# Expert feed-forward phase: interleaving the next chunk's row transposes and evacuations with the down projection, and trimming work on partly filled last chunks

A Trainium2 kernel in raw Bass, reviewed for correctness before it was run.

## The reference

~~~python
import numpy as np
import jax
import jax.numpy as jnp
def _softmax(x, axis=-1):
    return jax.nn.softmax(x, axis=axis)
def _gelu(x):
    return jax.nn.gelu(x, approximate=True)
def _silu(x):
    return jax.nn.silu(x)
def _sigmoid(x):
    return jax.nn.sigmoid(x)
def _layernorm(x, axis=-1, eps=1e-05):
    m = jnp.mean(x, axis=axis, keepdims=True)
    v = jnp.var(x, axis=axis, keepdims=True)
    return (x - m) / jnp.sqrt(v + eps)
def _scatter_add(tgt, idx, src, axis=0):
    return tgt.at[idx].add(src)
def _segment_sum(src, seg, n):
    return jax.ops.segment_sum(src, seg, n)
kernel_name = 'mk_decoder_preln_d1_seqx_r2_042e71'
def setup_inputs(seed: int=0):
    np.random.seed(seed)
    _w = jnp.asarray
    def _rec_inputs():
        import jax
        import jax.numpy as jnp
        _rk = jax.random.key(seed)
        x = 7.22e-05 + 1 * jax.random.normal(jax.random.fold_in(_rk, 1), (2, 2048, 512), jnp.float32)
        _lenS = 2048 - jax.random.randint(jax.random.fold_in(_rk, 7), (2,), 0, max(1, 2048 // 4) + 1, jnp.int32)
        _lenS2 = 77 - jax.random.randint(jax.random.fold_in(_rk, 8), (2,), 0, max(1, 77 // 4) + 1, jnp.int32)
        _ctx_1024P = jax.random.normal(jax.random.fold_in(_rk, 11), (2, 16, 512), jnp.float32)
        _ctx_1024c = jax.random.dirichlet(jax.random.fold_in(_rk, 511), 0.3 * jnp.ones((16,), jnp.float32), (2, 77))
        _ctx_1024t = jnp.einsum('bsk,bkd->bsd', _ctx_1024c, _ctx_1024P)
        _ctx_1024t = _ctx_1024t * jax.lax.rsqrt(jnp.mean(jnp.square(_ctx_1024t)) + 1e-12) * 0.953939
        ctx_1024 = 4.13588e-05 + 0.999923 * (_ctx_1024t + 0.3 * jax.random.normal(jax.random.fold_in(_rk, 611), (2, 77, 512), jnp.float32))
        _validS = jnp.arange(2048)[None, :] < _lenS[:, None]
        _validS2 = jnp.arange(77)[None, :] < _lenS2[:, None]
        _causal = jnp.tril(jnp.ones((2048, 2048), dtype=bool))
        mask_BxS2_bk0 = jnp.logical_not(jnp.broadcast_to(_validS2[:, :], (2, 77)))
        return (x, ctx_1024, mask_BxS2_bk0)
    x, ctx_1024, mask_BxS2_bk0 = _rec_inputs()
    def _L0_attn_setup():
        import jax, jax.numpy as jnp
        import numpy as np
        EPS = 1e-06
        def _feature_map(x):
            return jax.nn.elu(x) + 1.0
        key = jax.random.key(seed)
        ks = jax.random.split(key, 4)
        B, L, C = (4, 4096, 512)
        s = 1.0 / np.sqrt(C)
        x = jax.random.normal(ks[0], (B, L, C), dtype=jnp.float32)
        Wq = jax.random.normal(ks[1], (C, C), dtype=jnp.float32) * s
        Wk = jax.random.normal(ks[2], (C, C), dtype=jnp.float32) * s
        Wv = jax.random.normal(ks[3], (C, C), dtype=jnp.float32) * s
        bq = jnp.zeros((C,), jnp.float32)
        bk = jnp.zeros((C,), jnp.float32)
        bv = jnp.zeros((C,), jnp.float32)
        return {'x': x, 'Wq': Wq, 'bq': bq, 'Wk': Wk, 'bk': bk, 'Wv': Wv, 'bv': bv}
    _L0_attn_all = _L0_attn_setup()
    _L0_attn_in = {k: v for k, v in _L0_attn_all.items() if k in ('Wq', 'bq', 'Wk', 'bk', 'Wv', 'bv')}
    del _L0_attn_all
    def _L0_xattn_setup():
        import math
        import jax, jax.numpy as jnp
        import numpy as np
        HIDDEN = 512
        NUM_HEADS = 16
        HEAD_DIM = HIDDEN // NUM_HEADS
        B, S = (4, 1024)
        def _layer_norm_scores(x, eps=1e-08):
            mean = jnp.mean(x, axis=-1, keepdims=True)
            sigma = jnp.std(x, axis=-1, keepdims=True, ddof=1)
            return (x - mean) / (sigma + eps)
        key = jax.random.key(seed)
        ks = jax.random.split(key, 10)
        sc_in = 1.0 / math.sqrt(HIDDEN)
        inp = {'query': jax.random.normal(ks[0], (B, S, HIDDEN), jnp.float32), 'key': jax.random.normal(ks[1], (B, S, HIDDEN), jnp.float32), 'value': jax.random.normal(ks[2], (B, S, HIDDEN), jnp.float32), 'mask': jax.random.randint(ks[3], (B, S), 0, 2).astype(bool), 'Wq': jax.random.normal(ks[4], (HIDDEN, HEAD_DIM), jnp.float32) * sc_in, 'bq': jnp.zeros((HEAD_DIM,), jnp.float32), 'Wk': jax.random.normal(ks[5], (HIDDEN, HEAD_DIM), jnp.float32) * sc_in, 'bk': jnp.zeros((HEAD_DIM,), jnp.float32), 'Wv': jax.random.normal(ks[6], (HIDDEN, HEAD_DIM), jnp.float32) * sc_in, 'bv': jnp.zeros((HEAD_DIM,), jnp.float32), 'Wout': jax.random.normal(ks[7], (HIDDEN, HIDDEN), jnp.float32) * sc_in, 'bout': jnp.zeros((HIDDEN,), jnp.float32), 'seq_mask': 0}
        return inp
    _L0_xattn_all = _L0_xattn_setup()
    _L0_xattn_in = {k: v for k, v in _L0_xattn_all.items() if k in ('Wq', 'bq', 'Wk', 'bk', 'Wv', 'bv', 'Wout', 'bout')}
    del _L0_xattn_all
    def _L0_ffn_setup():
        import jax, jax.numpy as jnp
        import numpy as np
        B, C, D = (2, 1024, 512)
        I = 1024
        E, K = (8, 2)
        CF = 1.25
        key = jax.random.key(seed)
        k1, k2, k3, k4 = jax.random.split(key, 4)
        scale = 0.02
        return {'hidden_states': jax.random.normal(k1, (B, C, D), jnp.float32), 'Wg': jax.random.normal(k2, (E, D), jnp.float32) * scale, 'W1': jax.random.normal(k3, (E, D, 2 * I), jnp.float32) * scale, 'W2': jax.random.normal(k4, (E, I, D), jnp.float32) * scale}
    _L0_ffn_all = _L0_ffn_setup()
    _L0_ffn_in = {k: v for k, v in _L0_ffn_all.items() if k in ('Wg', 'W1', 'W2')}
    del _L0_ffn_all
    return {'x': x, 'ctx_1024': ctx_1024, 'mask_BxS2_bk0': mask_BxS2_bk0, 'L0_attn_Wq': _L0_attn_in['Wq'], 'L0_attn_bq': _L0_attn_in['bq'], 'L0_attn_Wk': _L0_attn_in['Wk'], 'L0_attn_bk': _L0_attn_in['bk'], 'L0_attn_Wv': _L0_attn_in['Wv'], 'L0_attn_bv': _L0_attn_in['bv'], 'L0_xattn_Wq': _L0_xattn_in['Wq'], 'L0_xattn_bq': _L0_xattn_in['bq'], 'L0_xattn_Wk': _L0_xattn_in['Wk'], 'L0_xattn_bk': _L0_xattn_in['bk'], 'L0_xattn_Wv': _L0_xattn_in['Wv'], 'L0_xattn_bv': _L0_xattn_in['bv'], 'L0_xattn_Wout': _L0_xattn_in['Wout'], 'L0_xattn_bout': _L0_xattn_in['bout'], 'L0_ffn_Wg': _L0_ffn_in['Wg'], 'L0_ffn_W1': _L0_ffn_in['W1'], 'L0_ffn_W2': _L0_ffn_in['W2']}
def reference(x, ctx_1024, mask_BxS2_bk0, L0_attn_Wq, L0_attn_bq, L0_attn_Wk, L0_attn_bk, L0_attn_Wv, L0_attn_bv, L0_xattn_Wq, L0_xattn_bq, L0_xattn_Wk, L0_xattn_bk, L0_xattn_Wv, L0_xattn_bv, L0_xattn_Wout, L0_xattn_bout, L0_ffn_Wg, L0_ffn_W1, L0_ffn_W2):
    import jax
    import jax.numpy as jnp
    def _L0_attn_ref(x, Wq, bq, Wk, bk, Wv, bv):
        import jax, jax.numpy as jnp
        import numpy as np
        EPS = 1e-06
        def _feature_map(x):
            return jax.nn.elu(x) + 1.0
        B, L, C = x.shape
        H = 8
        D = C // H
        q = x @ Wq + bq
        k = x @ Wk + bk
        v = x @ Wv + bv
        q = q.reshape(B, L, H, D)
        k = k.reshape(B, L, H, D)
        v = v.reshape(B, L, H, D)
        Q = _feature_map(q)
        K = _feature_map(k)
        v_len = jnp.asarray(L, v.dtype)
        v_scaled = v / v_len
        KV = jnp.einsum('nshd,nshv->nhdv', K, v_scaled)
        Z = 1.0 / (jnp.einsum('nlhd,nhd->nlh', Q, K.sum(axis=1)) + EPS)
        out = jnp.einsum('nlhd,nhdv,nlh->nlhv', Q, KV, Z) * v_len
        return out.reshape(B, L, C)
    def _L0_xattn_ref(query, key, value, mask, Wq, bq, Wk, bk, Wv, bv, Wout, bout, seq_mask):
        import math
        import jax, jax.numpy as jnp
        import numpy as np
        HIDDEN = 512
        NUM_HEADS = 16
        HEAD_DIM = HIDDEN // NUM_HEADS
        B, S = (4, 1024)
        def _layer_norm_scores(x, eps=1e-08):
            mean = jnp.mean(x, axis=-1, keepdims=True)
            sigma = jnp.std(x, axis=-1, keepdims=True, ddof=1)
            return (x - mean) / (sigma + eps)
        q = query @ Wq + bq
        k = key @ Wk + bk
        v = value @ Wv + bv
        scores = jnp.einsum('bqd,bkd->bqk', q, k) / math.sqrt(HIDDEN)
        scores = _layer_norm_scores(scores)
        m = jnp.broadcast_to(mask[:, None, :], scores.shape)
        if seq_mask:
            tri = jnp.triu(jnp.ones(scores.shape[-2:], bool), k=1)
            m = m | tri[None]
        scores = scores + jnp.where(m, jnp.float32(-1e-32), jnp.float32(0.0))
        attn = jax.nn.softmax(scores, axis=-1)
        head = jnp.einsum('bqk,bkd->bqd', attn, v)
        attention = jnp.tile(head, (1, 1, NUM_HEADS))
        return attention @ Wout + bout
    def _L0_ffn_ref(hidden_states, Wg, W1, W2):
        import jax, jax.numpy as jnp
        import numpy as np
        B, C, D = (2, 1024, 512)
        I = 1024
        E, K = (8, 2)
        CF = 1.25
        Bx, Cx, d = hidden_states.shape
        N = Bx * Cx
        cap = int(N * K * CF / E)
        x = hidden_states.reshape(N, d)
        logits = x @ Wg.T
        top_v, top_i = jax.lax.top_k(logits, K)
        gates = jax.nn.softmax(top_v, axis=-1)
        flat_e = top_i.reshape(N * K)
        gates_f = gates.reshape(N * K)
        tok = jnp.repeat(jnp.arange(N), K)
        onehot = jax.nn.one_hot(flat_e, E, dtype=jnp.int32)
        pos = jnp.cumsum(onehot, axis=0) - 1
        pos_f = jnp.take_along_axis(pos, flat_e[:, None], axis=1)[:, 0]
        keep = pos_f < cap
        pos_safe = jnp.where(keep, pos_f, cap)
        exp_batches = jnp.zeros((E, cap, d), x.dtype).at[flat_e, pos_safe].set(x[tok], mode='drop')
        h = jnp.einsum('ecd,edf->ecf', exp_batches, W1)
        inp, gate = jnp.split(h, 2, axis=-1)
        h = jax.nn.gelu(inp, approximate=False) * gate
        exp_out = jnp.einsum('eci,eid->ecd', h, W2)
        gathered = exp_out[flat_e, jnp.minimum(pos_safe, cap - 1)]
        contrib = jnp.where(keep, gates_f, 0.0)[:, None] * gathered
        out = jax.ops.segment_sum(contrib, tok, num_segments=N)
        return out.reshape(Bx, Cx, d)
    x = x + _L0_attn_ref(_layernorm(x, axis=-1), L0_attn_Wq, L0_attn_bq, L0_attn_Wk, L0_attn_bk, L0_attn_Wv, L0_attn_bv)
    x = x + _L0_xattn_ref(_layernorm(x, axis=-1), ctx_1024, ctx_1024, mask_BxS2_bk0, L0_xattn_Wq, L0_xattn_bq, L0_xattn_Wk, L0_xattn_bk, L0_xattn_Wv, L0_xattn_bv, L0_xattn_Wout, L0_xattn_bout, 0)
    x = x + _L0_ffn_ref(_layernorm(x, axis=-1), L0_ffn_Wg, L0_ffn_W1, L0_ffn_W2)
    return x
_drawn_inputs = setup_inputs
def setup_inputs(seed=0):
    import zlib
    import numpy as np
    out = dict(_drawn_inputs(seed))
    spreads = {'L0_attn_bq': (0.0, 0.8),
     'L0_attn_bk': (0.0, 0.8),
     'L0_attn_bv': (0.0, 0.1),
     'L0_xattn_bq': (0.0, 0.336),
     'L0_xattn_bk': (0.0, 0.8),
     'L0_xattn_bv': (0.0, 0.1),
     'L0_xattn_bout': (0.0, 0.1)}
    factors = {'L0_attn_Wq': 8.0, 'L0_attn_Wk': 8.0, 'L0_attn_Wv': 2.812}
    for name, (base, spread) in spreads.items():
        noise = np.random.default_rng([zlib.crc32(name.encode()), seed]).standard_normal(out[name].shape)
        drawn = base * np.exp(spread * noise) if base else spread * noise
        out[name] = jnp.asarray(drawn.astype(out[name].dtype))
    for name, factor in factors.items():
        out[name] = (out[name] * factor).astype(out[name].dtype)
    return out
~~~

## The kernel before

This version passed the check below.

Parts that the change does not touch are left out, as marked.

~~~python
from contextlib import ExitStack
import concourse.bass as bass
from concourse import mybir
F32 = mybir.dt.float32
F32R = mybir.dt.float32r
BF16 = mybir.dt.bfloat16
U32 = mybir.dt.uint32
I32 = mybir.dt.int32
U8 = mybir.dt.uint8
ALU = mybir.AluOpType
ACT = mybir.ActivationFunctionType
AX = mybir.AxisListType
P = 128
D = 512
KC = D // P
NB, S = 2, 2048
N = NB * S
GT = 512
NG = S // GT
TI = GT // P
H, HD = 8, 64
PAIRS = H // 2
HW = HD + 1
PW = 2 * HW
CK, XH = 77, 32
PADW = 96
EX, TOPK, INNER = 8, 2, 1024
CAP = int(N * TOPK * 1.25 / EX)
ET = CAP // P
FJ = INNER // P
W1P, W2P = FJ, FJ // 2
WP = W1P + W2P
STG = 4
CHUNKS = [4, 4, 2]
SLOTS = EX * CAP
PHANTOM = CAP
TRASH = SLOTS + PHANTOM
TABLE = TRASH + N * TOPK
LN_EPS, Z_EPS, SIG_EPS = 1e-5, 1e-6, 1e-8
DVE_B, POOL_B = 112, 24
def decoder(nc, x, wq, wk, wv, bq, bk, bv, ctxT, xwqT, xbq, xwk, xbk, xwv4, xbv4, wout, bout,
            mask, wg, w1, w2, out):
    x3d = nc.dram_tensor("x3_rows", (N + P, D), F32, kind="Internal").ap()
    table = nc.dram_tensor("slot_table", (TABLE, 2), U32, kind="Internal").ap()
# ... lines 45 to 190 left out
    with ExitStack() as ctx:
        pg = ctx.enter_context(nc.psum_tensor("pg", [P, 4, 512], F32))
        pt = [ctx.enter_context(nc.psum_tensor(f"pt{i}", [P, 512], F32)) for i in range(2)]
        pj = [ctx.enter_context(nc.psum_tensor(f"pj{i}", [P, 512], F32)) for i in range(2)]
        def sem(name):
            return ctx.enter_context(nc.semaphore(name))
# ... lines 197 to 276 left out
        SETUP_LOADS = 17
# ... lines 278 to 287 left out
        def _(sp):
# ... lines 289 to 342 left out
            with sp.Fori(1, EX) as e:
                sp.wait_ge(s_etc, e)
                sp.dma_start(etab_next[:], table_t[:, bass.ds(e * ET, ET)]).then_inc(s_etab, 16)
                for s in range(WP):
                    sp.wait_ge(s_w_lo, e * WP + s - STG + 1)
                    if s < W1P:
                        src = w1[bass.ds(e, 1), s].rearrange("o p n -> (o p) n")
                    else:
                        src = w2[bass.ds(e, 1)].rearrange("o (q f p) n -> (o q) p f n",
                                                          q=W2P, p=P)[s - W1P]
                    sp.dma_start(dst(s), src).then_inc(s_wst[s % STG], 16)
            sp.wait_ge(s_etc, EX)
            sp.dma_start(etab_next[:], table_t[:, EX * ET:(EX + 1) * ET]).then_inc(s_etab, 16)
            tiles = sp.value_load(meta[0:1, 1, EX:EX + 1], min_val=0, max_val=EX * ET)
            wait_alone(sp, s_add, 16 * tiles)
        @block.gpsimd
        def _(pool):
# ... lines 360 to 389 left out
            with pool.Fori(0, NB) as b:
# ... lines 391 to 401 left out
                def k_sums(g):
                    for i in range(TI):
                        wait_alone(pool, s_fm, b * NG * 2 * TI + g * 2 * TI + i + 1)
                        if g == 0 and i == 0:
                            ins = p.tensor_copy(k_sum[:], kf[i % 2][:])
                        else:
                            wait_alone(pool, s_ks, b * NG * TI + g * TI + i)
                            ins = p.tensor_tensor(k_sum[:], k_sum[:], kf[i % 2][:], ALU.add)
# ... lines 410 to 436 left out
                assert n[0] == POOL_B, n[0]
            def gather(src_tab, t0, tiles):
                for i in range(tiles):
                    p.indirect_dma_start(
                        out=xg[:, i, :], out_offset=None, in_=x3d,
                        in_offset=bass.IndirectOffsetOnAxis(ap=src_tab[:, t0 + i, 0:1], axis=0)
                    ).then_inc(s_xg, 16)
            pool.wait_ge(s_meta, 1)
            pool.wait_ge(s_etab, 16)
            gather(etab_next, 0, CHUNKS[0])
            with pool.Fori(0, EX) as e:
                count = pool.value_load(meta[0:1, 0, bass.ds(e, 1)], min_val=0, max_val=CAP)
                tb = pool.value_load(meta[0:1, 1, bass.ds(e, 1)], min_val=0, max_val=EX * ET)
                wait_alone(pool, s_add, 16 * tb)
                wait_alone(pool, s_xg, 16 * tb + 16 * CHUNKS[0])
                p.tensor_copy(etab[:], etab_next[:]).then_inc(s_etc, 1)
                wait_alone(pool, s_etc, e + 1)
                def ahead(c, tiles, from_next):
                    wait_alone(pool, s_xet, tb + 4 * c + CHUNKS[c])
                    if from_next:
                        wait_alone(pool, s_etab, 16 * (e + 2))
                        gather(etab_next, 0, tiles)
                    else:
                        gather(etab, 4 * (c + 1), tiles)
                def add_rows(c):
                    for i in range(CHUNKS[c]):
                        t = 4 * c + i
                        wait_alone(pool, s_yev, tb + t + 1)
                        wait_alone(pool, s_add, 16 * (tb + t))
                        p.indirect_dma_start(
                            out=out, out_offset=bass.IndirectOffsetOnAxis(ap=etab[:, t, 0:1], axis=0),
                            in_=ost[i % 2][:], in_offset=None, compute_op=ALU.add).then_inc(s_add, 16)
                with pool.If(count > 4 * P):
                    ahead(0, CHUNKS[1], False)
                    add_rows(0)
                    with pool.If(count > 8 * P):
                        ahead(1, CHUNKS[2], False)
                        add_rows(1)
                        ahead(2, CHUNKS[0], True)
                        add_rows(2)
                    with pool.Else():
                        ahead(1, CHUNKS[0], True)
                        add_rows(1)
                with pool.Else():
                    ahead(0, CHUNKS[0], True)
                    add_rows(0)
        @block.scalar
        def _(act):
# ... lines 485 to 494 left out
            with act.Fori(0, NB) as b:
                JG = 2 * TI
# ... lines 497 to 500 left out
                def job(g, j):
                    n = b * NG * JG + g * JG + j
                    act.wait_ge(s_proj, n + 1)
                    if g or j >= 2:
                        act.wait_ge(s_fm, n - 1)
                    bias = 0.0 if j < TI else bq_c[:, j - TI:j - TI + 1]
                    a.activation(fe[j % 2][:], pj[j % 2][:], ACT.Exp, bias=bias)
                    a.activation(frl[j % 2][:], pj[j % 2][:], ACT.Relu, bias=bias).then_inc(s_feat, 1)
                def khi(g, i):
                    act.wait_ge(s_fm, b * NG * JG + g * JG + i + 1)
# ... lines 511 to 517 left out
                    for j in range(JG):
                        job(g, j)
                        if 1 <= j <= TI:
                            khi(g, j - 1)
                act.wait_ge(s_g, (b + 1) * NG)
                for c in range(2):
                    a.activation(gT[:, c, :], pg[:, c, :], ACT.Copy)
                act.wait_ge(s_krow, b + 1)
                a.activation(ksum_row[:], pj[0][0:1, :], ACT.Copy).then_inc(s_krev, 1)
                nt = [0]
                def turned(dst):
                    for k in range(KC):
                        nt[0] += 1
                        act.wait_ge(s_bt, b * (2 * KC + 1) * NG + nt[0])
                        a.activation(dst[:, k, :], pt[0][:], ACT.Copy).then_inc(s_btev, 1)
                for g in range(NG + 1):
                    if g < NG:
                        act.wait_ge(s_xn2, b * NG + g + 1)
                        turned(xT2)
                    if g >= 1:
                        turned(xT3)
                    if g < NG:
                        act.wait_ge(s_ex, b * NG + g + 1)
                        a.activation(sc[:], sc[:], ACT.Exp).then_inc(s_e, 1)
                    if g >= 1:
                        act.wait_ge(s_gd, b * NG + g)
                        a.activation(ge[:], gd[:], ACT.Exp).then_inc(s_ge, 1)
                    if g < NG:
                        nt[0] += 1
                        act.wait_ge(s_bt, b * (2 * KC + 1) * NG + nt[0])
                        a.activation(sT[:], pt[0][0:CK, :], ACT.Copy).then_inc(s_btev, 1)
                assert nt[0] == (2 * KC + 1) * NG
            act.wait_ge(s_meta, 1)
            def w_dst(s):
                return (w1_hi[:, s].rearrange("p k n -> p (k n)") if s < W1P else
                        w2_hi[:, 2 * (s - W1P):2 * (s - W1P) + 2].rearrange("p f n -> p (f n)"))
            def split(e, s, final):
                act.wait_ge(s_wst[s % STG], e * (16 * WP // STG) + 16 * (s // STG + 1))
                if final is not None and s < W1P:
                    act.wait_ge(s_h, final * FJ + s + 1)
                a.activation(w_dst(s), stage[s % STG][:], ACT.Copy).then_inc(s_w_hi, 1)
            def evac_x(first, tiles):
                for i in range(tiles):
                    act.wait_ge(s_xet, first + i + 1)
                    a.activation(xe_hi[:, :, i * P:(i + 1) * P],
                                 pt[i % 2][:].rearrange("p (k t) -> p k t", k=KC), ACT.Copy).then_inc(s_xehi, 1)
            evac_x(0, CHUNKS[0])
            for s in range(WP):
                split(0, s, None)
            with act.Fori(0, EX) as e:
                count = act.value_load(meta[0:1, 0, bass.ds(e, 1)], min_val=0, max_val=CAP)
                tb = act.value_load(meta[0:1, 1, bass.ds(e, 1)], min_val=0, max_val=EX * ET)
                ib = act.value_load(meta[0:1, 2, bass.ds(e, 1)], min_val=0, max_val=EX * 3)
                final = act.value_load(meta[0:1, 3, bass.ds(e + 1, 1)], min_val=0, max_val=EX * 3)
                ntb = act.value_load(meta[0:1, 1, bass.ds(e + 1, 1)], min_val=0, max_val=EX * ET)
                def jobs(c):
                    w = CHUNKS[c] * P
                    act.wait_ge(s_y, tb + 4 * c)
                    for j in range(FJ + 1):
                        if j < FJ:
                            act.wait_ge(s_h, (ib + c) * FJ + j + 1)
                            if j >= 2:
                                act.wait_ge(s_hp, (ib + c) * FJ + j - 1)
                            a.activation(gl[j % 2][:, 0:w], pg[:, j % 2, 0:w], ACT.Gelu).then_inc(s_gl, 1)
                        if j >= 1:
                            act.wait_ge(s_hp, (ib + c) * FJ + j)
                            a.activation(hg_hi[:, j - 1, 0:w], hp[(j - 1) % 2][:, 0:w],
                                         ACT.Copy).then_inc(s_hghi, 1)
                def outs(c, last):
                    per = W1P // CHUNKS[c]
                    for i in range(CHUNKS[c]):
                        t = 4 * c + i
                        if last:
                            with act.If(e < EX - 1):
                                for s in range(i * per, (i + 1) * per):
                                    split(e + 1, s, final)
                        act.wait_ge(s_y, tb + t + 1)
                        act.wait_ge(s_etc, e + 1)
                        if c or i >= 2:
                            act.wait_ge(s_add, 16 * (tb + t - 1))
                        a.activation(ost[i % 2][:], pj[i % 2][:], ACT.Copy,
                                     scale=etab[:, t, 1:2].bitcast(F32)).then_inc(s_yev, 1)
                jobs(0)
                with act.If(count > 4 * P):
                    evac_x(tb + 4, CHUNKS[1])
                    outs(0, False)
                    jobs(1)
                    with act.If(count > 8 * P):
                        evac_x(tb + 8, CHUNKS[2])
                        outs(1, False)
                        jobs(2)
                        evac_x(tb + 10, CHUNKS[0])
                        outs(2, True)
                    with act.Else():
                        evac_x(tb + 8, CHUNKS[0])
                        outs(1, True)
                with act.Else():
                    evac_x(tb + 4, CHUNKS[0])
                    outs(0, True)
                with act.If(e < EX - 1):
                    act.wait_ge(s_y, ntb)
                    for s in range(W1P, WP):
                        split(e + 1, s, final)
        @block.tensor
        def _(pe):
            def three(o, lh, ll, rh, rl, start, stop):
                nc.tensor.matmul(o, lh, rh, start=start, stop=False)
                nc.tensor.matmul(o, lh, rl, start=False, stop=False)
                return nc.tensor.matmul(o, ll, rh, start=False, stop=stop)
            mm = nc.tensor.matmul
            pe.wait_ge(s_setup_in, 16 * SETUP_LOADS)
            pe.wait_ge(s_const, 2)
            for k in range(KC):
                mm(pj[0][0:XH, 0:NB * CK], xwk_sb[:, k, :], ctx_sb[:, k, :], start=k == 0, stop=k == KC - 1)
            for k in range(KC):
                ins = mm(pj[1][:, 0:NB * CK], xwv_sb[:, k, :], ctx_sb[:, k, :], start=k == 0, stop=k == KC - 1)
            ins.then_inc(s_xset, 1)
            pe.wait_ge(s_xev, 1)
            for m in range(KC):
                mm(pt[m // 3][:, m % 3 * NB * CK:(m % 3 + 1) * NB * CK], xwqT_sb[:, m * P:(m + 1) * P], kT[:],
                   start=True, stop=True)
            mm(pt[1][:, NB * CK:2 * NB * CK], bq_b[:], kT[:], start=True, stop=True).then_inc(s_xset, 1)
            for b in range(NB):
                for r in range(KC):
                    mm(pg[0:CK, b, :], vT[:, b * CK:(b + 1) * CK], wout_sb[:, r, :], start=r == 0, stop=False)
                mm(pg[0:CK, b, :], ones[0:1, 0:CK], bout_sb[:], start=False, stop=True).then_inc(s_xset, 1)
            pe.wait_ge(s_xev, 3)
            pe.wait_ge(s_vpev, NB)
            pe.wait_ge(s_wlo, 3)
            pe.wait_ge(s_whi, 3)
            with pe.Fori(0, NB) as b:
                JG = 2 * TI
                def turn(g):
                    pe.wait_ge(s_xn, b * NG + g + 1)
                    for k in range(KC):
                        if g or k >= 2:
                            pe.wait_ge(s_tlo, b * NG * KC + g * KC + k - 1)
                        for i in range(TI):
                            ins = nc.tensor.transpose(pt[k % 2][:, i * P:(i + 1) * P],
                                                      xn[:, i, k * P:(k + 1) * P], ident[:])
                        ins.then_inc(s_t, 1)
                def project(g):
                    for j in range(JG):
# ... lines 661 to 663 left out
                        if g or j >= 2:
                            pe.wait_ge(s_feat, n - 1)
                        o = pj[j % 2][:]
                        if j < TI:
                            tk = slice(j * P, (j + 1) * P)
                            mm(o, ones_r[:], bk_hi[:], start=True, stop=False)
                            mm(o, ones_r[:], bk_lo[:], start=False, stop=False)
                            for k in range(KC):
                                ins = three(o, xT_hi[:, k, tk], xT_lo[:, k, tk], wk_hi[:, k, :], wk_lo[:, k, :],
                                            False, k == KC - 1)
                        else:
                            m = slice((j - TI) * P, (j - TI + 1) * P)
                            for k in range(KC):
                                ins = three(o, wq_hi[:, k, m], wq_lo[:, k, m], xT_hi[:, k, :], xT_lo[:, k, :],
                                            k == 0, k == KC - 1)
                        ins.then_inc(s_proj, 1)
                def gram(g):
                    pe.wait_ge(s_xnlo, b * NG + g + 1)
                    for i in range(TI):
                        pe.wait_ge(s_klo, b * NG * TI + g * TI + i + 1)
                        for c in range(KC):
                            m = slice(c * P, (c + 1) * P)
                            ins = three(pg[:, c, :], xn_hi[:, i, m], xn_lo[:, i, m], k_hi[:, i, :], k_lo[:, i, :],
                                        g == 0 and i == 0, g == NG - 1 and i == TI - 1)
                    ins.then_inc(s_g, 1)
# ... lines 689 to 695 left out
                pe.wait_ge(s_feat, (b + 1) * NG * JG)
                mm(pj[0][0:1, :], ones[:, 0:1], k_sum[:], start=True, stop=True).then_inc(s_krow, 1)
                pe.wait_ge(s_krev, b + 1)
                for m in range(KC):
                    mm(pj[1][:, m:m + 1], ksum_row[0:1, m * P:(m + 1) * P], ones[0:1, 0:1], start=True, stop=True)
                pe.wait_ge(s_gev, b + 1)
                for m in range(KC):
                    cols = slice(m * P, (m + 1) * P)
                    for c in range(KC):
                        mm(pt[0][:, cols], gT[:, c, cols], wv_sb[:, c, cols], start=c == 0, stop=False)
                    ins = mm(pt[0][:, cols], ksum_row[0:1, cols], bv_row[0:1, cols], start=False, stop=True)
                ins.then_inc(s_kv, 1)
                def attend(g, tiles):
                    for i in tiles:
                        n = b * NG * TI + g * TI + i
                        if g or i >= 2:
                            pe.wait_ge(s_oev, n - 1)
                        for q in range(PAIRS):
                            ins = mm(pg[:, 2 * (i % 2) + q // 2, (q % 2) * PW:(q % 2 + 1) * PW],
                                     qT[:, q, g * GT + i * P:g * GT + (i + 1) * P], kv[:, q, :], start=True, stop=True)
                        ins.then_inc(s_o, 1)
                nt = [0]
                BT = (2 * KC + 1) * NG
# ... lines 719 to 729 left out
                def scores(g):
# ... lines 731 to 733 left out
                    for i in range(TI):
                        for k in range(KC):
                            ins = mm(pj[0][:, i * PADW:(i + 1) * PADW], xT2[:, k, i * P:(i + 1) * P],
                                     wqk[:, k, bass.ds(b * PADW, PADW)], start=k == 0, stop=k == KC - 1)
                    ins.then_inc(s_s, 1)
                def values(g):
# ... lines 740 to 745 left out
                    for i in range(TI):
                        if i >= 2:
                            pe.wait_ge(s_x2t, b * NG * TI + g * TI + i - 1)
                        bank = pj[1] if i % 2 == 0 else pt[1]
                        mm(bank[:], sT[:, i * P:(i + 1) * P], vp[:, bass.ds(b * D, D)],
                           start=True, stop=True).then_inc(s_x2p, 1)
                def logits(g):
                    pe.wait_ge(s_xn3, b * NG + g + 1)
                    turn_b(xn3)
                    pe.wait_ge(s_btev, b * BT + nt[0])
                    if g + 1 < NG:
                        pe.wait_ge(s_sev, b * NG + g + 2)
                    for i in range(TI):
                        for k in range(KC):
                            ins = mm(pj[0][:, i * PADW:(i + 1) * PADW], xT3[:, k, i * P:(i + 1) * P], wgp[:, k, :],
                                     start=k == 0, stop=k == KC - 1)
                    ins.then_inc(s_lgp, 1)
                def positions(g):
                    pe.wait_ge(s_hot, b * NG + g + 1)
                    bank = pj[0]
                    for i in range(TI):
                        for q in range(i + 1):
                            mm(bank[:, i * EX:(i + 1) * EX], (tri if q == i else onesb)[:], hot[:, q, :],
                               start=q == 0, stop=q == i)
                    for q in range(TI):
                        ins = mm(bank[:, TI * EX:(TI + 1) * EX], onesb[:], hot[:, q, :], start=q == 0, stop=q == TI - 1)
                    ins.then_inc(s_pos, 1)
                pe.wait_ge(s_kvev, b + 1)
                attend(0, range(TI))
                for g in range(NG + 1):
                    if g < NG:
                        scores(g)
                    if g >= 1:
                        logits(g - 1)
                    if g + 1 < NG:
                        attend(g + 1, range(2))
                    if g >= 1:
                        positions(g - 1)
                    if g + 1 < NG:
                        attend(g + 1, range(2, TI))
                    if g < NG:
                        values(g)
                    if g >= 1:
                        pe.wait_ge(s_posev, b * NG + g)
            pe.wait_ge(s_meta, 1)
            def turn_rows(first, tiles):
                pe.wait_ge(s_xg, 16 * (first + tiles))
                for i in range(tiles):
                    if i >= 2:
                        pe.wait_ge(s_xelo, first + i - 1)
                    for k in range(KC):
                        ins = nc.tensor.transpose(pt[i % 2][:, k * P:(k + 1) * P], xg[:, i, k * P:(k + 1) * P], ident[:])
                    ins.then_inc(s_xet, 1)
            turn_rows(0, CHUNKS[0])
            with pe.Fori(0, EX) as e:
                count = pe.value_load(meta[0:1, 0, bass.ds(e, 1)], min_val=0, max_val=CAP)
                tb = pe.value_load(meta[0:1, 1, bass.ds(e, 1)], min_val=0, max_val=EX * ET)
                ib = pe.value_load(meta[0:1, 2, bass.ds(e, 1)], min_val=0, max_val=EX * 3)
                def up(c):
                    w = CHUNKS[c] * P
                    pe.wait_ge(s_xelo, tb + 4 * c + CHUNKS[c])
                    for j in range(FJ):
                        if c == 0:
                            pe.wait_ge(s_w_lo, e * WP + j + 1)
                        if j >= 2:
                            pe.wait_ge(s_hp, (ib + c) * FJ + j - 1)
                        for half in range(2):
                            m = slice(half * P, (half + 1) * P)
                            for k in range(KC):
                                ins = three(pg[:, 2 * half + j % 2, 0:w], w1_hi[:, j, k, m], w1_lo[:, j, k, m],
                                            xe_hi[:, k, 0:w], xe_lo[:, k, 0:w], k == 0, k == KC - 1)
                        ins.then_inc(s_h, 1)
                def down(c):
                    if c == 0:
                        pe.wait_ge(s_w_lo, (e + 1) * WP)
                    for i in range(CHUNKS[c]):
                        m = slice(i * P, (i + 1) * P)
                        pe.wait_ge(s_yev, tb + 4 * c + max(i - 1, 0))
                        for j in range(FJ):
                            if i == 0:
                                pe.wait_ge(s_hglo, (ib + c) * FJ + j + 1)
                            ins = three(pj[i % 2][:], hg_hi[:, j, m], hg_lo[:, j, m], w2_hi[:, j, :], w2_lo[:, j, :],
                                        j == 0, j == FJ - 1)
                        ins.then_inc(s_y, 1)
                up(0)
                with pe.If(count > 4 * P):
                    turn_rows(tb + 4, CHUNKS[1])
                    down(0)
                    up(1)
                    with pe.If(count > 8 * P):
                        turn_rows(tb + 8, CHUNKS[2])
                        down(1)
                        up(2)
                        turn_rows(tb + 10, CHUNKS[0])
                        down(2)
                    with pe.Else():
                        turn_rows(tb + 8, CHUNKS[0])
                        down(1)
                with pe.Else():
                    turn_rows(tb + 4, CHUNKS[0])
                    down(0)
        @block.vector
        def _(dve):
            v = nc.vector
            n = [0]
            def step(ins):
                n[0] += 1
                ins.then_inc(s_dself, 1)
                dve.wait_ge(s_dself, n[0])
            def low(dst, src, hi):
                return v.tensor_tensor(dst, src, hi.bitcast(F32), ALU.subtract)
            dve.wait_ge(s_whi, 1)
            low(wk_lo[:], wk_raw[:], wk_hi[:]).then_inc(s_wlo, 1)
            dve.wait_ge(s_whi, 2)
            low(wq_lo[:], wq_raw[:], wq_hi[:]).then_inc(s_wlo, 1)
            dve.wait_ge(s_setup_in, 16 * SETUP_LOADS)
            v.tensor_copy(bq_b[:], xbq_sb[:].broadcast_to([XH, P]))
            dve.wait_ge(s_xset, 1)
            v.tensor_scalar(kT[:], pj[0][0:XH, 0:NB * CK], xbk_sb[:], float(D) ** -0.5, ALU.add, ALU.mult)
            v.tensor_scalar(vT[:], pj[1][:, 0:NB * CK], xbv_sb[:], None, ALU.add).then_inc(s_xev, 1)
            dve.wait_ge(s_whi, 3)
            low(bk_lo[:], bk_row[:], bk_hi[:]).then_inc(s_wlo, 1)
            dve.wait_ge(s_const, 2)
            dve.wait_ge(s_xset, 2)
            for m in range(KC):
                v.tensor_copy(wqk[:, m, :].rearrange("p (b c) -> p b c", b=NB)[:, :, 0:CK],
                              pt[m // 3][:, m % 3 * NB * CK:(m % 3 + 1) * NB * CK]
                              .rearrange("p (b c) -> p b c", b=NB))
            v.tensor_copy(sbias[:], pt[1][:, NB * CK:2 * NB * CK].rearrange("p (b c) -> p b c", b=NB)
                          ).then_inc(s_xev, 1)
            v.tensor_scalar(maskf[:].rearrange("p b c -> p (b c)"), mask_sb[:], -1e-32, None, ALU.mult)
            v.tensor_copy(iota8[:], iota8i[:])
            v.tensor_copy(tok[:], toki[:])
            v.tensor_copy(trash[:], trashi[:])
            v.tensor_copy(wgp[:, :, 0:EX], wg_sb[:]).then_inc(s_xev, 1)
            dve.wait_ge(s_xev, 3)
            with dve.Fori(0, NB) as b:
                n[0] = 0
                ns = [0]
                JG = 2 * TI
                def link(ins, alone=False):
                    n[0] += 1
                    ins.then_inc(s_dve, 1)
                    (wait_alone if alone else wait)(dve, s_dve, b * DVE_B + n[0])
                def aggregate():
                    for i in range(TI):
# ... lines 892 to 894 left out
                def normalise(dst, src):
# ... lines 896 to 899 left out
                    return ins
                def stats_in(g, tiles):
                    if tiles[0] == 0:
                        dve.wait_ge(s_xin, 16 * (b * NG + g + 1))
                    for i in tiles:
                        ins = v.bn_stats(st[:, i, :], x_in[:, i, :])
                    return ins
# ... lines 907 to 910 left out
                def job(g, j):
                    m = b * NG * JG + g * JG + j
                    dve.wait_ge(s_feat, m + 1)
                    if j < TI:
# ... lines 915 to 917 left out
                        dst = kf[j % 2][:]
                    else:
                        dst = qT[:, j - TI, g * GT:(g + 1) * GT]
                    v.scalar_tensor_tensor(dst, fe[j % 2][:], 1.0, frl[j % 2][:], ALU.min, ALU.add
                                           ).then_inc(s_fm, 1)
                link(stats_in(0, range(TI)), True)
                aggregate()
                normalise(xn, x_in).then_inc(s_xn, 1)
# ... lines 926 to 951 left out
                v.tensor_copy(kv[HD:P, :, HW:HW + HD], kvp[HD:P, :, HD:P])
                v.tensor_copy(kv[0:HD, :, HD], pj[1][0:HD, 0:PAIRS])
                v.tensor_copy(kv[HD:P, :, HW + HD], pj[1][HD:P, 0:PAIRS]).then_inc(s_kvev, 1)
                def attention_out(g):
                    x1 = xr[g % 2]
                    dve.wait_ge(s_xr, 16 * (b * NG + g + 1))
                    for pair in range(TI // 2):
# ... lines 959 to 976 left out
                        for q in range(2):
                            ins = v.bn_stats(st[:, 2 * pair + q, :], x1[:, 2 * pair + q, :])
                    link(ins, True)
                    aggregate()
                    normalise(xn2, x1).then_inc(s_xn2, 1)
                def softmax(g):
                    dve.wait_ge(s_s, b * NG + g + 1)
                    v.tensor_tensor(sc[:], pj[0][:, 0:TI * PADW].rearrange("p (i c) -> p i c", c=PADW)[:, :, 0:CK],
                                    sbias[:, bass.ds(b, 1), :].broadcast_to([P, TI, CK]), ALU.add).then_inc(s_sev, 1)
                    dve.wait_ge(s_sev, b * NG + g + 1)
                    for i in range(TI):
                        ins = v.bn_stats(st2[:, i, :], sc[:, i, :])
                    link(ins, True)
                    for i in range(TI):
                        ins = v.bn_aggr(mv2[:, i, :], st2[:, i, :])
# ... lines 992 to 1001 left out
                def cross_out(g):
# ... lines 1003 to 1006 left out
                    for i in range(TI + 1):
                        m = b * NG * TI + g * TI + i
                        if i < TI:
                            dve.wait_ge(s_x2p, m + 1)
                            bank = pj[1] if i % 2 == 0 else pt[1]
                            v.scalar_tensor_tensor(x2[:, i, :], bank[:], sinv[:, i:i + 1], x2[:, i, :],
                                                   ALU.mult, ALU.add).then_inc(s_x2t, 1)
                        if i >= 1:
                            dve.wait_ge(s_x2t, m)
                            ins = v.bn_stats(st[:, i - 1, :], x2[:, i - 1, :])
                    link(ins, True)
                    aggregate()
                    dve.wait_ge(s_st, 32 * (b * NG + g))
                    normalise(xn3, x2).then_inc(s_xn3, 1)
                def route(g):
                    dve.wait_ge(s_lgp, b * NG + g + 1)
                    v.tensor_copy(lg[:], pj[0][:, 0:TI * PADW].rearrange("p (i c) -> p i c", c=PADW)[:, :, 0:EX]
                                  ).then_inc(s_lgev, 1)
                    wait_alone(dve, s_lgev, b * NG + g + 1)
                    for i in range(TI):
                        ins = v.max(top[:, i, :], lg[:, i, :])
                    link(ins, True)
                    for i in range(TI):
                        ins = v.max_index(topi[:, i, :], top[:, i, :], lg[:, i, :])
# ... lines 1031 to 1041 left out
                def place_tokens(g):
                    dve.wait_ge(s_pos, b * NG + g + 1)
                    link(v.tensor_tensor(pos[:], pj[0][:, 0:TI * EX].rearrange("p (i e) -> p i e", e=EX),
                                         carry[:].unsqueeze(1).broadcast_to([P, TI, EX]), ALU.add))
                    v.tensor_tensor(carry[:], pj[0][:, TI * EX:(TI + 1) * EX], carry[:], ALU.add).then_inc(s_posev, 1)
                    link(v.tensor_tensor(ohp[:], oh[:], pos[:].unsqueeze(2).broadcast_to([P, TI, TOPK, EX]), ALU.mult))
                    link(v.tensor_reduce(pe_[:], ohp[:], AX.X, ALU.add))
# ... lines 1049 to 1091 left out
            def split(e, s):
                dve.wait_ge(s_w_hi, e * WP + s + 1)
                lo, hi = w_parts(s)
                low(lo, stage[s % STG][:], hi).then_inc(s_w_lo, 1)
            def evac_x(first, tiles):
                for i in range(tiles):
                    dve.wait_ge(s_xehi, first + i + 1)
                    low(xe_lo[:, :, i * P:(i + 1) * P], pt[i % 2][:].rearrange("p (k t) -> p k t", k=KC),
                        xe_hi[:, :, i * P:(i + 1) * P]).then_inc(s_xelo, 1)
# ... lines 1101 to 1103 left out
            with dve.Fori(0, EX) as e:
# ... lines 1105 to 1107 left out
                def jobs(c):
                    w = CHUNKS[c] * P
                    for j in range(FJ + 1):
                        if j < FJ:
                            dve.wait_ge(s_gl, (ib + c) * FJ + j + 1)
                            dve.wait_ge(s_hglo, (ib + c) * FJ + max(j - 1, 0))
                            v.tensor_tensor(hp[j % 2][:, 0:w], gl[j % 2][:, 0:w], pg[:, 2 + j % 2, 0:w],
                                            ALU.mult).then_inc(s_hp, 1)
                        if j >= 1:
                            dve.wait_ge(s_hghi, (ib + c) * FJ + j)
                            dve.wait_ge(s_hp, (ib + c) * FJ + j)
                            low(hg_lo[:, j - 1, 0:w], hp[(j - 1) % 2][:, 0:w],
                                hg_hi[:, j - 1, 0:w]).then_inc(s_hglo, 1)
                jobs(0)
                with dve.If(count > 4 * P):
# ... lines 1123 to 1135 left out
def kernel(x, ctx_1024, mask_BxS2_bk0, L0_attn_Wq, L0_attn_bq, L0_attn_Wk, L0_attn_bk, L0_attn_Wv,
# ... lines 1137 to 1143 left out
    arrays = {
# ... lines 1145 to 1150 left out
        "xwv4": np.tile(a(L0_xattn_Wv), (1, P // XH)).reshape(KC, P, P).transpose(1, 0, 2),
        "xbv4": np.tile(a(L0_xattn_bv), P // XH).reshape(P, 1),
# ... lines 1153 to 1160 left out
    for name, value in arrays.items():
        arrays[name] = value = np.ascontiguousarray(value)
        args[name] = nc.dram_tensor(name, value.shape, mybir.dt.from_np(value.dtype), kind="ExternalInput").ap()
    args["out"] = nc.dram_tensor("out_rows", (N + P, D), F32, kind="ExternalOutput").ap()
# ... lines 1165 to 1168 left out
~~~

## The change

The expert loop used to turn all of the next chunk's gathered rows before starting the down projection. The new version turns two tiles first and the rest after the first output tile, so TensorE does not stand idle on gathers and evacuations, and ScalarE splits its evacuations to match. Each tile's transpose now starts as soon as its own gather has arrived. The last chunk of an expert runs the up and down projections on as many tiles as hold tokens, but at least two; unused output tiles get one cheap matmul so that all semaphore counts stay fixed.

~~~diff
--- before.py
+++ after.py
@@ -556,13 +556,13 @@
                 if final is not None and s < W1P:
                     act.wait_ge(s_h, final * FJ + s + 1)
                 a.activation(w_dst(s), stage[s % STG][:], ACT.Copy).then_inc(s_w_hi, 1)
             def evac_x(first, tiles):
-                for i in range(tiles):
+                for i in tiles:
                     act.wait_ge(s_xet, first + i + 1)
                     a.activation(xe_hi[:, :, i * P:(i + 1) * P],
                                  pt[i % 2][:].rearrange("p (k t) -> p k t", k=KC), ACT.Copy).then_inc(s_xehi, 1)
-            evac_x(0, CHUNKS[0])
+            evac_x(0, range(CHUNKS[0]))
             for s in range(WP):
                 split(0, s, None)
             with act.Fori(0, EX) as e:
                 count = act.value_load(meta[0:1, 0, bass.ds(e, 1)], min_val=0, max_val=CAP)
@@ -582,12 +582,17 @@
                         if j >= 1:
                             act.wait_ge(s_hp, (ib + c) * FJ + j)
                             a.activation(hg_hi[:, j - 1, 0:w], hp[(j - 1) % 2][:, 0:w],
                                          ACT.Copy).then_inc(s_hghi, 1)
-                def outs(c, last):
+                def outs(c, last, ahead):
                     per = W1P // CHUNKS[c]
+                    following = tb + 4 * c + CHUNKS[c]
                     for i in range(CHUNKS[c]):
                         t = 4 * c + i
+                        if i == 0:
+                            evac_x(following, range(2))
+                        if i == 1:
+                            evac_x(following, range(2, ahead))
                         if last:
                             with act.If(e < EX - 1):
                                 for s in range(i * per, (i + 1) * per):
                                     split(e + 1, s, final)
@@ -598,23 +603,18 @@
                         a.activation(ost[i % 2][:], pj[i % 2][:], ACT.Copy,
                                      scale=etab[:, t, 1:2].bitcast(F32)).then_inc(s_yev, 1)
                 jobs(0)
                 with act.If(count > 4 * P):
-                    evac_x(tb + 4, CHUNKS[1])
-                    outs(0, False)
+                    outs(0, False, CHUNKS[1])
                     jobs(1)
                     with act.If(count > 8 * P):
-                        evac_x(tb + 8, CHUNKS[2])
-                        outs(1, False)
+                        outs(1, False, CHUNKS[2])
                         jobs(2)
-                        evac_x(tb + 10, CHUNKS[0])
-                        outs(2, True)
+                        outs(2, True, CHUNKS[0])
                     with act.Else():
-                        evac_x(tb + 8, CHUNKS[0])
-                        outs(1, True)
+                        outs(1, True, CHUNKS[0])
                 with act.Else():
-                    evac_x(tb + 4, CHUNKS[0])
-                    outs(0, True)
+                    outs(0, True, CHUNKS[0])
                 with act.If(e < EX - 1):
                     act.wait_ge(s_y, ntb)
                     for s in range(W1P, WP):
                         split(e + 1, s, final)
@@ -788,22 +788,22 @@
                     if g >= 1:
                         pe.wait_ge(s_posev, b * NG + g)
             pe.wait_ge(s_meta, 1)
             def turn_rows(first, tiles):
-                pe.wait_ge(s_xg, 16 * (first + tiles))
-                for i in range(tiles):
+                for i in tiles:
+                    pe.wait_ge(s_xg, 16 * (first + i + 1))
                     if i >= 2:
                         pe.wait_ge(s_xelo, first + i - 1)
                     for k in range(KC):
                         ins = nc.tensor.transpose(pt[i % 2][:, k * P:(k + 1) * P], xg[:, i, k * P:(k + 1) * P], ident[:])
                     ins.then_inc(s_xet, 1)
-            turn_rows(0, CHUNKS[0])
+            turn_rows(0, range(CHUNKS[0]))
             with pe.Fori(0, EX) as e:
                 count = pe.value_load(meta[0:1, 0, bass.ds(e, 1)], min_val=0, max_val=CAP)
                 tb = pe.value_load(meta[0:1, 1, bass.ds(e, 1)], min_val=0, max_val=EX * ET)
                 ib = pe.value_load(meta[0:1, 2, bass.ds(e, 1)], min_val=0, max_val=EX * 3)
-                def up(c):
-                    w = CHUNKS[c] * P
+                def up(c, tiles):
+                    w = tiles * P
                     pe.wait_ge(s_xelo, tb + 4 * c + CHUNKS[c])
                     for j in range(FJ):
                         if c == 0:
                             pe.wait_ge(s_w_lo, e * WP + j + 1)
@@ -814,37 +814,47 @@
                             for k in range(KC):
                                 ins = three(pg[:, 2 * half + j % 2, 0:w], w1_hi[:, j, k, m], w1_lo[:, j, k, m],
                                             xe_hi[:, k, 0:w], xe_lo[:, k, 0:w], k == 0, k == KC - 1)
                         ins.then_inc(s_h, 1)
-                def down(c):
+                def down(c, tiles, ahead):
+                    following = tb + 4 * c + CHUNKS[c]
+                    turn_rows(following, range(2))
                     if c == 0:
                         pe.wait_ge(s_w_lo, (e + 1) * WP)
                     for i in range(CHUNKS[c]):
                         m = slice(i * P, (i + 1) * P)
                         pe.wait_ge(s_yev, tb + 4 * c + max(i - 1, 0))
-                        for j in range(FJ):
-                            if i == 0:
-                                pe.wait_ge(s_hglo, (ib + c) * FJ + j + 1)
-                            ins = three(pj[i % 2][:], hg_hi[:, j, m], hg_lo[:, j, m], w2_hi[:, j, :], w2_lo[:, j, :],
-                                        j == 0, j == FJ - 1)
+                        if i < tiles:
+                            for j in range(FJ):
+                                if i == 0:
+                                    pe.wait_ge(s_hglo, (ib + c) * FJ + j + 1)
+                                ins = three(pj[i % 2][:], hg_hi[:, j, m], hg_lo[:, j, m], w2_hi[:, j, :],
+                                            w2_lo[:, j, :], j == 0, j == FJ - 1)
+                        else:
+                            ins = mm(pj[i % 2][:], w1_hi[:, 0, 0, 0:P], w2_hi[:, 0, :], start=True, stop=True)
                         ins.then_inc(s_y, 1)
-                up(0)
+                        if i == 0:
+                            turn_rows(following, range(2, ahead))
+                def chunk(c, tiles, ahead):
+                    up(c, tiles)
+                    down(c, tiles, ahead)
+                def last_chunk(c):
+                    with pe.If(count > (4 * c + 3) * P):
+                        chunk(c, 4, CHUNKS[0])
+                    with pe.Else():
+                        with pe.If(count > (4 * c + 2) * P):
+                            chunk(c, 3, CHUNKS[0])
+                        with pe.Else():
+                            chunk(c, 2, CHUNKS[0])
                 with pe.If(count > 4 * P):
-                    turn_rows(tb + 4, CHUNKS[1])
-                    down(0)
-                    up(1)
+                    chunk(0, 4, CHUNKS[1])
                     with pe.If(count > 8 * P):
-                        turn_rows(tb + 8, CHUNKS[2])
-                        down(1)
-                        up(2)
-                        turn_rows(tb + 10, CHUNKS[0])
-                        down(2)
+                        chunk(1, 4, CHUNKS[2])
+                        chunk(2, 2, CHUNKS[0])
                     with pe.Else():
-                        turn_rows(tb + 8, CHUNKS[0])
-                        down(1)
+                        last_chunk(1)
                 with pe.Else():
-                    turn_rows(tb + 4, CHUNKS[0])
-                    down(0)
+                    last_chunk(0)
         @block.vector
         def _(dve):
             v = nc.vector
             n = [0]
~~~

## The check

The check is the build for the chip, then a run in the instruction-level simulator with its race detector on. The run must end, and the outputs must be finite and agree with the reference within bounds. The ways it can end:

A. it passes
B. a data race: two accesses to the same memory (SBUF, PSUM or DRAM) that nothing orders, a PSUM bank conflict among them
C. a semaphore race: a wait that different increments can meet, or an increment or clear that is not ordered with a wait and can change what the wait sees
D. deadlock or hang: instructions wait on each other for ever, whether the build finds the cycle, the simulator stops, or the run times out
E. NaN or inf turns up in an output or on the way
F. wrong values: finite, but they differ from the reference by more than the check allows
G. a read of memory that was never written or still holds another tile's data, or an access out of bounds
H. the build refuses the kernel: no space, an operand or instruction that the hardware rules do not allow, or a check of the builder such as low-precision accumulation
I. the chip stops the program with an error

## The review, before the run

**1. Gather to transpose, `s_xg` (least trusted).** GpSimd's `gather` issues up to four indirect DMAs back to back. Each carries `.then_inc(s_xg, 16)`, and no wait stands between them.

Before, TensorE waited once for `16 * (first + tiles)`, the sum of everything issued. Only full completion of all gathers could meet that value. Now it waits `pe.wait_ge(s_xg, 16 * (first + i + 1))` per tile.

For the first call, `turn_rows(0, range(CHUNKS[0]))`, four DMAs are in flight and can raise the semaphore to 64, while the first wait asks for 16. Any of the four can supply that 16. On the chip it can also be a mixture, four engine completions from each.

The Trainium skill's DMA page ("DMA: Bandwidth & Descriptors") says that two in-flight DMAs sharing a semaphore can satisfy an earlier DMA's count before that DMA has landed. It asks for one semaphore per in-flight slot. Being issued from one queue does not order completion.

So the wait for 16 does not prove that `xg[:, 0, :]` is written, and the waits for 32 and 48 are equally ambiguous. Only the wait for 64 is exact. The same holds in the loop for every four-tile or two-tile `ahead`.

Elsewhere the visible code avoids this pattern. Weight stages use `s_wst[s % STG]`, one semaphore per slot. `add_rows` waits for `16 * (tb + t)` before each new add. The setup loads are awaited as one total. Nothing closes this suspicion.

**2. `pt` banks.** Tiles 0 and 1 of the next chunk overwrite `pt` after `up(c)`, which waited for `s_xelo` of the whole current chunk. Tiles 2 and 3 wait for `s_xelo >= first + i - 1`, so DVE has finished with that bank. ScalarE's read precedes DVE's through `s_xehi`. Safe.

**3. `xe_hi`/`xe_lo` reuse.** ScalarE writes only after `s_xet`, which TensorE raises after `up(c)` in its own order. Safe.

**4. Deadlock.** DVE stays in its evacuation until ScalarE reaches `i == 1`.
- ScalarE's weight splits at `i == 0` cover slots 0–1, or 0–3 when `c == 2`. Their loads need `s_w_lo` of at most `(e + 1) * WP`, which expert e's own splits supply.
- Slot 4 needs DVE's first new split, and ScalarE reaches that slot only after `evac_x(following, range(2, ahead))`.
- TensorE's tiles 2 and 3 follow output tile 0, which ScalarE can drain.

No cycle found.

**5. Counts.** `s_xet`, `s_xehi` and `s_xelo` still advance by 4, 4/2 and 4 per chunk. `range(2, 2)` is empty when `ahead` is 2. `s_y` still rises once per tile, dummy or not, and `s_h` rises eight per chunk.

**6. Trimmed tiles.** With `count <= (4c + 2) * P`, two tiles suffice; up to `(4c + 3) * P`, three. Correct for c = 0 and 1. `chunk(2, 2, ...)` covers counts from 1025 to 1280.

ScalarE and DVE still read `pg` at full width. The extra columns hold finite values from `gram`, `attend` or an earlier `up`. A `start` matmul clears written-bits, not data, and setup already reads such columns in `pt`. The resulting `hg` columns feed no real output tile.

**7. Dummy matmul.** It reads `w1_hi[:, 0, 0, 0:P]` and `w2_hi[:, 0, :]`, of matching shape.
- ScalarE may be refilling `w1_hi` slot 0 for e + 1. The dummy runs only at `i >= 2`, after `s_yev >= tb + 4c + 1`. That increment comes from the `ost` activation that follows slots 0 and 1 on the in-order ScalarE. The refill is ordered first.
- `w2_hi` is refilled only after `act.wait_ge(s_y, ntb)`.
- Results are finite. These tiles hold only padding slots, which should carry zero gates or trash rows; that fill is in lines not shown.

**8. Other.** `pj` reuse keeps its `s_yev` gates. The nested If/Else blocks follow an existing form. Numerics for real tiles are unchanged.

Chances: A 15%, B 9%, C 68%, D 3%, E 1%, F 2%, G 1%, H 1%, I 0%.

Forecast: C.

## The result

The version failed with a semaphore race.

~~~text
SemaphoreRace: PE (I-4070) waits for semaphore $167 rows_gathered >= 16, which can be met by Pool (I-963) (incremented it to 16) and also by Pool (I-972) (incremented it to 64): on hardware the wait may pass after either.
~~~

## The repair

A later version passed the same check. Against the failing version:

~~~diff
--- before.py
+++ after.py
@@ -782,27 +782,27 @@
                     if g >= 1:
                         positions(g - 1)
                     if g + 1 < NG:
                         attend(g + 1, range(2, TI))
                     if g < NG:
                         values(g)
                     if g >= 1:
                         pe.wait_ge(s_posev, b * NG + g)
             pe.wait_ge(s_meta, 1)
-            def turn_rows(first, tiles):
+            def turn_rows(first, tiles, total):
+                pe.wait_ge(s_xg, 16 * (first + total))
                 for i in tiles:
-                    pe.wait_ge(s_xg, 16 * (first + i + 1))
                     if i >= 2:
                         pe.wait_ge(s_xelo, first + i - 1)
                     for k in range(KC):
                         ins = nc.tensor.transpose(pt[i % 2][:, k * P:(k + 1) * P], xg[:, i, k * P:(k + 1) * P], ident[:])
                     ins.then_inc(s_xet, 1)
-            turn_rows(0, range(CHUNKS[0]))
+            turn_rows(0, range(CHUNKS[0]), CHUNKS[0])
             with pe.Fori(0, EX) as e:
                 count = pe.value_load(meta[0:1, 0, bass.ds(e, 1)], min_val=0, max_val=CAP)
                 tb = pe.value_load(meta[0:1, 1, bass.ds(e, 1)], min_val=0, max_val=EX * ET)
                 ib = pe.value_load(meta[0:1, 2, bass.ds(e, 1)], min_val=0, max_val=EX * 3)
                 def up(c, tiles):
                     w = tiles * P
                     pe.wait_ge(s_xelo, tb + 4 * c + CHUNKS[c])
                     for j in range(FJ):
                         if c == 0:
@@ -811,35 +811,35 @@
                             pe.wait_ge(s_hp, (ib + c) * FJ + j - 1)
                         for half in range(2):
                             m = slice(half * P, (half + 1) * P)
                             for k in range(KC):
                                 ins = three(pg[:, 2 * half + j % 2, 0:w], w1_hi[:, j, k, m], w1_lo[:, j, k, m],
                                             xe_hi[:, k, 0:w], xe_lo[:, k, 0:w], k == 0, k == KC - 1)
                         ins.then_inc(s_h, 1)
                 def down(c, tiles, ahead):
                     following = tb + 4 * c + CHUNKS[c]
-                    turn_rows(following, range(2))
+                    turn_rows(following, range(2), ahead)
                     if c == 0:
                         pe.wait_ge(s_w_lo, (e + 1) * WP)
                     for i in range(CHUNKS[c]):
                         m = slice(i * P, (i + 1) * P)
                         pe.wait_ge(s_yev, tb + 4 * c + max(i - 1, 0))
                         if i < tiles:
                             for j in range(FJ):
                                 if i == 0:
                                     pe.wait_ge(s_hglo, (ib + c) * FJ + j + 1)
                                 ins = three(pj[i % 2][:], hg_hi[:, j, m], hg_lo[:, j, m], w2_hi[:, j, :],
                                             w2_lo[:, j, :], j == 0, j == FJ - 1)
                         else:
                             ins = mm(pj[i % 2][:], w1_hi[:, 0, 0, 0:P], w2_hi[:, 0, :], start=True, stop=True)
                         ins.then_inc(s_y, 1)
-                        if i == 0:
-                            turn_rows(following, range(2, ahead))
+                        if i == 0 and ahead > 2:
+                            turn_rows(following, range(2, ahead), ahead)
                 def chunk(c, tiles, ahead):
                     up(c, tiles)
                     down(c, tiles, ahead)
                 def last_chunk(c):
                     with pe.If(count > (4 * c + 3) * P):
                         chunk(c, 4, CHUNKS[0])
                     with pe.Else():
                         with pe.If(count > (4 * c + 2) * P):
                             chunk(c, 3, CHUNKS[0])
~~~

## Why

**The fault.** GpSimd's `gather` issues one indirect DMA per tile, each ending in `.then_inc(s_xg, 16)`, with no wait between them. Before the main loop it runs `gather(etab_next, 0, CHUNKS[0])`, so four DMAs can be in flight together on one semaphore.

The changed `turn_rows` waits inside its tile loop: `pe.wait_ge(s_xg, 16 * (first + i + 1))`. That treats the count as if it named the gather that produced it. The semaphore only sums completions.

**The arithmetic of the message.** A threshold of 16 needs `first + i + 1 = 1`, so `first = 0` and `i = 0`. That is the call `turn_rows(0, range(CHUNKS[0]))` before the loop. Calls inside the loop have `first = tb + 4 * c + CHUNKS[c]`. `tb` is at least 0 and the chunk terms add at least 4, so their smallest threshold is 16 × 5 = 80.

The four gathers bring `s_xg` to 16, 32, 48 and 64. The simulator recorded Pool I-963 as the increment to 16 and Pool I-972 as the increment to 64. By count these are the first and fourth increments. Nothing orders the four completions, so the last recorded one could equally supply the first 16. TensorE could then transpose `xg[:, 0, :]` while the gather that fills it is still running.

**Why the old form passed.** The earlier version waited once for `16 * (first + tiles)`. GpSimd issues the next batch only after `wait_alone(pool, s_xet, tb + 4 * c + CHUNKS[c])`, which means every tile of the current batch has been transposed. When TensorE waits for the total, no further gather can have been issued. That value is reached only when every gather of the batch has completed.

**The repair.** The lines that remove the fault are the new parameter `total`, the wait `pe.wait_ge(s_xg, 16 * (first + total))` ahead of the tile loop, and the call sites that pass `CHUNKS[0]` or `ahead`. The per-tile wait is deleted. Every call waits for its whole batch, each half of a split one included: 64 before the loop, `16 * (following + ahead)` inside it. For the second half the value is still exact, because `s_xet` cannot reach the batch's end before tiles 2 and 3 are transposed.

This cures the fault, since the wait now proves that all the rows have arrived. It gives up the start of each tile as its own gather lands. The rest of the change stays: two tiles turned before the down projection, the remainder after output tile 0, and the trimmed last chunks.

The guard `if i == 0 and ahead > 2` is a companion, not the cure. With `ahead` equal to 2 the second call has no tiles, and the hoisted wait would be emitted with nothing behind it. In the failing version that call emitted nothing.

**Not settled.** The message names one wait and stops there. By the same arithmetic the waits for 32 and 48, and the early waits inside the loop, are equally ambiguous; whether the tool would report each was not run. One semaphore per `xg` tile could keep the early start; that too was not run.

## On a chip

Yes, it could do harm: TensorE could transpose rows of `xg` that have not landed, and whatever `xg` held before could enter the expert; nothing shown here would report it. This rests on the Trainium skill's DMA page, which says that DMAs in flight on one semaphore can fill an earlier one's count and reports stale partitions seen that way on trn2. No chip run of this kernel is shown.

## The review in hindsight

The review was right in both letter and place. The deciding step was to set the new per-tile wait against the issuing side: four gathers "back to back" with no wait between them, so that "Any of the four can supply that 16." It named the same value that the tool reported, and the call that this value points to. It also explained why the earlier total was exact.

The passing repair keeps the interleaving, the dummy matmul and the trimmed tiles, so it agrees with what the review cleared in items 2 to 7.

One small flaw is in item 5. "`s_xet`, `s_xehi` and `s_xelo` still advance by 4, 4/2 and 4 per chunk" is hard to read. The figures fit the size of the following batch (`CHUNKS[1]`, then `CHUNKS[2]` or `CHUNKS[0]`, then `CHUNKS[0]`), and the sentence does not say so. The forecast did not rest on it.

## What to carry to other kernels

When a wait for a whole batch of DMAs is split into waits for parts of it, look at the issuing side and count how many of those DMAs can be in flight on that semaphore. If more than one can, a partial count does not say which transfer landed; of the counts on that semaphore, only the full total shows that a given one has. Either keep the total, or give each in-flight slot its own semaphore, as the Trainium skill's DMA page advises. Check also that the next batch, or a slot's next transfer, cannot be issued before the waiter, or the issuing engine itself, has passed a wait for that count, or that count can become ambiguous as well.
